# Selective scan, head attention and two top-two expert layers with normalisation

A Trainium2 kernel in raw Bass, and a series of changes to it. Each change is traced through the code, then its result is given.

The kernel processes 4096 tokens in 8 groups of 512: a normalisation and a selective scan, a first expert layer, then a second normalisation stage, attention heads and a second expert layer. The tensor, vector, scalar, gpsimd and sync engines each run their own instruction stream, and explicit semaphores order every shared buffer; `Steps` orders dependent instructions within one engine. For each expert layer, gpsimd scatters token rows into 72 blocks of 128 slots in `slots_dram`, and sync loads the blocks into a four-deep ring `xrow`. The tensor, scalar and vector engines pass each block through `xrT`, `ph`, `hid` and `po` into `res`, interleaved with the scan or the heads, and gpsimd scatters `res` into `res_dram`. Sync then loads both results of every token into `decay`, and `combine` adds them to `x` with the weights in `topw`.

## The inputs

The reference program's inputs, by name, type and shape:

~~~text
L0_attn_x: float32 [16, 256, 128]
L0_attn_A_log: float32 [128, 16]
L0_attn_D_param: float32 [128]
L0_attn_W_bc: float32 [128, 32]
L0_attn_W_dt: float32 [128, 64]
L0_attn_W_dtproj: float32 [64, 128]
L0_attn_b_dtproj: float32 [128]
L0_ffn_gate_w: float32 [8, 128]
L0_ffn_w1: float32 [8, 128, 512]
L0_ffn_b1: float32 [8, 512]
L0_ffn_w2: float32 [8, 512, 128]
L0_ffn_b2: float32 [8, 128]
L1_attn_W_Q: float32 [128, 128]
L1_attn_W_K: float32 [128, 128]
L1_attn_W_V: float32 [128, 128]
L1_ffn_gamma: float32 [128]
L1_ffn_beta: float32 [128]
L1_ffn_Wg: float32 [8, 128]
L1_ffn_bg: float32 [8]
L1_ffn_W1: float32 [8, 512, 128]
L1_ffn_b1: float32 [8, 512]
L1_ffn_W2: float32 [8, 128, 512]
L1_ffn_b2: float32 [8, 128]
~~~

## The kernel

This version passes the check below. Parts that the changes do not touch are left out, as marked.

~~~python
from contextlib import ExitStack, contextmanager
import concourse.bass as bass
from concourse import mybir
ALU = mybir.AluOpType
ACT = mybir.ActivationFunctionType
AX_X = mybir.AxisListType.X
F32, F16, BF16 = mybir.dt.float32, mybir.dt.float16, mybir.dt.bfloat16
I32, U32 = mybir.dt.int32, mybir.dt.uint32
P = 128
SEQ, SLEN, D = 16, 256, 128
NTOK = SEQ * SLEN
TILES = NTOK // P
GROUPS = 8
TG = TILES // GROUPS
GC = TG * P
NS = 16
RANK = 64
NE = 8
HID = 512
HC = HID // P
HEADS, HD = 16, 8
LN_EPS = 1e-5
TOP_EPS = (1e-9, 1e-8)
BLOCKS = 72
FIRST = 2
BPG = BLOCKS // (GROUPS - FIRST)
ROWF = 2 * D + 2
XR = 4
assert BLOCKS >= 2 * TILES + NE - 1 and BPG % XR == 0
class Steps:
    def __init__(self, eng, sem):
        self.eng, self.sem, self.n, self.off = eng, sem, 0, 0
    def done(self, ins):
        ins.then_inc(self.sem, 1)
        self.n += 1
    def wait(self):
        self.eng.wait_ge(self.sem, self.off + self.n)
    def seq(self, ins):
        self.done(ins)
        self.wait()
    @contextmanager
    def loop(self, first, end, per):
        n0 = self.n
        with self.eng.Fori(first, end) as i:
            self.off = (i - first) * per
            yield i
        assert self.n == n0 + per, (self.n - n0, per)
        self.n, self.off = n0 + per * (end - first), 0
def hold_of(eng, held):
    return lambda: eng.sem_inc(held, 1)
def build(nc, a, out):
    ctx = ExitStack()
    with ctx:
        def sb(name, shape, dt=F32):
            return ctx.enter_context(nc.sbuf_tensor(name, shape, dt))
        def ps(name, shape, dt=F32):
            return ctx.enter_context(nc.psum_tensor(name, shape, dt))
        def sem(name):
            return ctx.enter_context(nc.semaphore(name))
        def dram(name, shape, dt):
            return nc.dram_tensor(name, shape, dt, kind="Internal").ap()
        slots_dram = [dram(f"slots{l}", [BLOCKS * P, ROWF], F16) for l in range(2)]
        NRES = 2 * NTOK
        res_dram = [dram(f"results{l}", [NRES, D], F32) for l in range(2)]
        x = sb("x", [P, TILES, D])
        xT = sb("xT", [P, NTOK])
        big = sb("big", [P, NTOK])
        parts = sb("parts", [P, NTOK], BF16)
        rows = sb("rows", [P, TILES, ROWF], F16)
        decay = sb("decay", [P, NS, GC])
        work = sb("work", [P, 8, GC])
        w1h = sb("w1h", [P, 2 * NE * HID], F16)
        w1l = sb("w1l", [P, 2 * NE * HID], F16)
        w2h = sb("w2h", [P, 2 * NE * HID], F16)
        w2l = sb("w2l", [P, 2 * NE * HID], F16)
        xrow = sb("xrow", [P, XR, ROWF], F16)
        xrT = sb("xrT", [P, 2, 2 * D], F16)
        hid = sb("hid", [P, 2, HID])
# ... lines 79 to 134 left out
        s_xT = sem("s_xT")
        s_lg, s_lgout = sem("s_lg"), sem("s_lgout")
        s_bc, s_parts = sem("s_bc"), sem("s_parts")
        s_low, s_lowout = sem("s_low"), sem("s_lowout")
        s_pre = sem("s_pre")
        s_soft = sem("s_soft")
        s_delta = sem("s_delta")
        s_mask, s_rank = sem("s_mask"), sem("s_rank")
        s_expin, s_expout = sem("s_expin"), sem("s_expout")
        s_topw = sem("s_topw")
        s_slot = sem("s_slot")
        s_bb, s_cb = sem("s_bb"), sem("s_cb")
        s_bx = sem("s_bx")
        s_a = sem("s_a")
        s_scan = sem("s_scan")
        s_prod = sem("s_prod")
        s_ysum = sem("s_ysum")
        s_yT, s_yTT = sem("s_yT"), sem("s_yTT")
        s_att = sem("s_att")
        s_xr, s_xrout = sem("s_xr"), sem("s_xrout")
        s_l1, s_gelu, s_hl = sem("s_l1"), sem("s_gelu"), sem("s_hl")
        s_l2, s_res = sem("s_l2"), sem("s_res")
        s_x1 = sem("s_x1")
        s_add = sem("s_add")
# ... lines 159 to 171 left out
        gb = parts_f[:, 3 * D:5 * D].rearrange("p (k d) -> p k d", k=2)
        fill = xrow[:, 0, :]
        tmp_a = hid_h[:, :, :].rearrange("p r c -> p (r c)").bitcast(F32)
        tmp_b = hid_l[:, :, :].rearrange("p r c -> p (r c)").bitcast(F32)
        yT = work[:, 7, :]
        xTg = work[:, 6, :]
        fill_id = fill[:, :].bitcast(I32)[:, D:D + 1]
        work_all = work[:, :, :].rearrange("p a c -> p (a c)")
        xn = work_all.rearrange("p (t c) -> p t c", c=D)
        x_all = x[:, :, :].rearrange("p t c -> p (t c)")
        xf = big[:, :].rearrange("p (t c) -> p t c", t=TILES)
        logits_all = logits[:, :, :].rearrange("p t k -> p (t k)")
        low = res[:, :, :].rearrange("p r c -> p (r c)")[0:RANK, :]
        product = decay_all.rearrange("p (k t c) -> p k t c", k=2, t=TG)
        SMALL = 13
        def ids_of(r):
            return xrow[:, r, :].bitcast(I32)[:, D:D + 1]
        def group(g):
            return bass.ds(g * GC, GC)
        def tile(g, t):
            return bass.ds(g * GC + t * P, P)
        def col(i):
            return bass.ds(i, 1)
        def blockno(l, g, j):
            return (g - FIRST) * BPG + (j + l * BLOCKS)
        def turn(l, g, j):
            return (g - FIRST) * (BPG // XR) + (j // XR + l * (BLOCKS // XR))
        def expert(e, g, j):
            return e.value_load(eid[0:1, col((g - FIRST) * BPG + j)], min_val=0, max_val=NE - 1)
        @block.sync
        def _(e):
            e.dma_start(x[:, :, :], a["x"].rearrange("(t p) d -> p t d", p=P)).then_inc(s_x, 16)
            small = [(wbc[:, 32 * q:32 * q + 32], a["W_bc"]) for q in range(3)]
            small += [(wdt[:, :], a["W_dt"]), (wdp[:, :], a["W_dtproj"]), (gate[:, 0, :], a["gate_0"]),
                      (gate[:, 1, :], a["gate_1"]), (cols[:, 0:1], a["b_dt"]),
                      (cols[:, 1:2], a["D_param"]), (cols[:, 2:2 + NS], a["A_log"]),
                      (b1[:, 0:NE * HC], a["b1_0"]), (b1[:, NE * HC:2 * NE * HC], a["b1_1"]),
                      (bgate[:, :], a["bg"].to_broadcast([P, NE]))]
            assert len(small) == SMALL
            for dst, src in small:
                e.dma_start(dst, src).then_inc(s_small, 16)
            for i in range(2 * NE):
                l, n = i // NE, i % NE
                if i >= 8:
                    e.wait_ge(s_wlo, i - 7)
                e.dma_start(stage[:, i % 8, 0:HID], a[f"w1_{l}"][n]).then_inc(s_stage[i % 8], 16)
                e.dma_start(stage[:, i % 8, HID:2 * HID], a[f"w2_{l}"][n]).then_inc(s_stage[i % 8], 16)
            e.wait_ge(s_const, 1)
            for l in range(2):
                e.dma_start(slots_dram[l].rearrange("(b p) c -> p b c", p=P),
                            fill[:, :].unsqueeze(1).to_broadcast([P, BLOCKS, ROWF])).then_inc(s_zeroed[l], 16)
            for l in range(2):
                e.wait_ge(s_disp[l], 16 * 2 * TILES)
                e.dma_start(b2, a[f"b2_{l}"].to_broadcast([P, NE * D])).then_inc(s_b2, 16)
                with e.Fori(FIRST, GROUPS) as g:
                    for j in range(BPG):
                        e.wait_ge(s_sent[j % XR], turn(l, g, j) * 16)
                        e.dma_start(xrow[:, j % XR, :], slots_dram[l][bass.ds(blockno(0, g, j) * P, P), :])\
                            .then_inc(s_row[j % XR], 16)
                for r in range(XR):
                    e.wait_ge(s_sent[r], 16 * (l + 1) * (BLOCKS // XR))
                e.wait_ge(s_att, (l + 1) * GROUPS)
                if l == 0:
                    for dst, src in ((wqkv, a["wqkv"]), (gb[:, 0, :], a["gamma"].to_broadcast([P, D])),
                                     (gb[:, 1, :], a["beta"].to_broadcast([P, D]))):
                        e.dma_start(dst, src).then_inc(s_late, 16)
                with e.Fori(0, GROUPS // 2) as pair:
                    for par in range(2):
                        gg = pair * 2
                        e.wait_ge(s_x1, gg + (par + 1 + l * GROUPS))
                        for k in range(2):
                            e.dma_start(decay[:, 2 * par + k, :].rearrange("p (t c) -> p t c", t=TG),
                                        res_dram[l][bass.ds((gg + par) * GC + k * NTOK, GC), :].rearrange(
                                            "(t p) c -> p t c", p=P)).then_inc(s_back[par], 16)
        @block.gpsimd
        def _(e):
            st = Steps(e, s_pool)
            hold = hold_of(e, s_held[0])
            e.memset(ones[:, :], 1.0).then_inc(s_ones, 1)
            e.memset(idf[:, :], 0.0)
            e.memset(idh[:, :], 0.0)
            e.memset(upper[:, :], 1.0)
            e.memset(pick[:, :], 0.0)
            e.iota(count_i[:, :], pattern=[[1, BLOCKS]], base=0, channel_multiplier=0)
            st.seq(e.memset(fill[:, :], 0.0))
            e.affine_select(out=idf[:, :], in_=idf[:, :], compare_op=ALU.not_equal, fill=1.0, base=0,
                            pattern=[[-1, P]], channel_multiplier=1)
            e.affine_select(out=idh[:, :], in_=idh[:, :], compare_op=ALU.not_equal, fill=1.0, base=0,
                            pattern=[[-1, P]], channel_multiplier=1)
            e.affine_select(out=upper[:, :], in_=upper[:, :], compare_op=ALU.is_gt, fill=0.0, base=0,
                            pattern=[[1, P]], channel_multiplier=-1)
            e.iota(fill_id, pattern=[[0, 1]], base=NRES, channel_multiplier=0)
            for q in range(3):
                st.seq(e.affine_select(out=pick[:, :], in_=pick[:, :], compare_op=ALU.not_equal, fill=1.0,
                                       base=-32 * q, pattern=[[-1, 2 * NS]], channel_multiplier=1))
            e.memset(eid[:, :], 0).then_inc(s_const, 1)
            for i in range(2 * NE):
                e.wait_ge(s_whi, i + 1)
                sl = slice(i * HID, (i + 1) * HID)
                e.tensor_tensor(w1l[:, sl], stage[:, i % 8, 0:HID], w1h[:, sl], ALU.subtract)
                e.tensor_tensor(w2l[:, sl], stage[:, i % 8, HID:2 * HID], w2h[:, sl], ALU.subtract).then_inc(s_wlo, 1)
            for l in range(2):
                if l == 1:
                    with e.Fori(0, GROUPS) as g:
                        e.wait_ge(s_xn, g + (GROUPS + 1))
                        hold()
                        e.tensor_tensor(x_all[:, group(g)], x_all[:, group(g)], work_all[:, group(g)],
                                        ALU.add).then_inc(s_add, 1)
                    e.wait_ge(s_late, 48)
                    with st.loop(0, GROUPS, 1) as g:
                        gt = xf[:, bass.ds(g * TG, TG), :]
                        e.wait_ge(s_xf, g + 1)
                        hold()
                        st.seq(e.tensor_tensor(gt, gt, gb[:, 0:1, :].to_broadcast([P, TG, D]), ALU.mult))
                        hold()
                        e.tensor_tensor(gt, gt, gb[:, 1:2, :].to_broadcast([P, TG, D]), ALU.add).then_inc(s_gb, 1)
                st.seq(e.iota(rows_id, pattern=[[P, TILES]], base=0, channel_multiplier=1))
                e.wait_ge(s_zeroed[l], 16)
                e.wait_ge(s_slot, l + 1)
                for k in range(2):
                    for t in range(TILES):
                        e.indirect_dma_start(slots_dram[l], bass.IndirectOffsetOnAxis(slot[:, k, t:t + 1], 0),
                                             rows[:, t, :], None).then_inc(s_disp[l], 16)
                    if k == 0:
                        e.wait_ge(s_disp[l], 16 * TILES)
                        st.seq(e.iota(rows_id, pattern=[[P, TILES]], base=NTOK, channel_multiplier=1))
                with e.Fori(FIRST, GROUPS) as g:
                    for j in range(BPG):
                        e.wait_ge(s_res, blockno(l, g, j) + 1)
                        hold()
                        e.indirect_dma_start(res_dram[l], bass.IndirectOffsetOnAxis(ids_of(j % XR), 0),
                                             res[:, j % XR, :], None, bounds_check=NRES - 1,
                                             oob_is_err=False).then_inc(s_sent[j % XR], 16)
        @block.scalar
        def _(e):
            st = Steps(e, s_act)
            hold = hold_of(e, s_held[1])
            e.wait_ge(s_small, 16 * SMALL)
            e.activation(avec[:, :], cols[:, 2:2 + NS], ACT.Exp).then_inc(s_aexp, 1)
            def rstd_of(n):
                e.wait_ge(s_var, n)
                st.seq(e.activation(ntmp[:, :], vare[:, :], ACT.Ln))
                e.activation(rstd[:, :], ntmp[:, :], ACT.Exp, scale=-0.5).then_inc(s_rstd, 1)
            def gate_exp(n):
                e.wait_ge(s_expin, n)
                e.activation(logits_all, logits_all, ACT.Exp).then_inc(s_expout, 1)
            rstd_of(1)
            with st.loop(0, GROUPS, 2) as g:
# ... lines 320 to 322 left out
                e.wait_ge(s_low, g + 1)
                e.copy(low, pb[0:RANK, 3, :]).then_inc(s_lowout, 1)
                e.wait_ge(s_pre, g + 1)
                st.seq(e.activation(tmp_a[:, :], ph[:, :], ACT.Abs, bias=cols[:, 0:1]))
# ... lines 327 to 335 left out
            def decays(g):
                for n in range(NS):
                    e.wait_ge(s_scan, g * NS + (n + 1))
                    hold()
                    e.activation(decay[:, n, :], big[:, group(g)], ACT.Exp, scale=avec[:, n:n + 1]).then_inc(s_a, 1)
            def block_in(l, g, j):
                e.wait_ge(s_xr, blockno(l, g, j) + 1)
                e.copy(xrT[:, j % 2, :], px[:, :]).then_inc(s_xrout, 1)
            def block_gelu(l, g, j):
                en = expert(e, g, j)
                e.wait_ge(s_l1, blockno(l, g, j) + 1)
                hold()
                for c in range(HC):
                    ins = e.activation(hid[:, j % 2, c * P:(c + 1) * P], ph[:, c * P:(c + 1) * P], ACT.Gelu,
                                       bias=b1[:, col(en * HC + (l * NE * HC + c))])
                ins.then_inc(s_gelu, 1)
            def blocks(l, g):
                block_in(l, g, 0)
                for j in range(BPG):
                    if j + 1 < BPG:
                        block_in(l, g, j + 1)
                    block_gelu(l, g, j)
# ... lines 358 to 360 left out
            with e.Fori(0, FIRST) as g:
                decays(g + 1)
            with e.Fori(FIRST, GROUPS - 1) as g:
                blocks(0, g)
                decays(g + 1)
            blocks(0, GROUPS - 1)
            rstd_of(2)
            with e.Fori(0, GROUPS) as g:
                e.wait_ge(s_xnT, g + (GROUPS + 1))
                hold()
                e.copy(xT[:, group(g)], py[:, :]).then_inc(s_xT, 1)
            rstd_of(3)
            with e.Fori(0, GROUPS) as g:
                e.wait_ge(s_xnT, g + (2 * GROUPS + 1))
                e.wait_ge(s_lg, g + GROUPS)
                e.copy(tmp_a[:, :], py[:, :]).then_inc(s_xT, 1)
            gate_exp(2)
            def head_input(g):
                e.wait_ge(s_qkv, g)
                hold()
                e.copy(xTg, xT[:, group(g)]).then_inc(s_xg, 1)
            def head_exps(g):
                e.wait_ge(s_qkv, g + 1)
                e.copy(work[:, 2, :].rearrange("p (t c) -> p t c", t=TG), pb[:, :, 2 * D:3 * D]).then_inc(s_v, 1)
                for k in range(2):
                    e.wait_ge(s_qks, g * 2 + (k + 1))
                    e.activation(work[:, k, :], work[:, k, :], ACT.Exp).then_inc(s_qke, 1)
            e.wait_ge(s_topw, 2)
            with e.Fori(0, FIRST) as g:
                head_input(g)
                head_exps(g)
            with e.Fori(FIRST, GROUPS) as g:
                head_input(g)
                head_exps(g)
                blocks(1, g)
            with e.Fori(0, GROUPS) as g:
                e.wait_ge(s_x1, g + (GROUPS + 3))
                e.dma_start(out[bass.ds(g * GC, GC), :].rearrange("(t p) d -> p t d", p=P),
                            x[:, bass.ds(g * TG, TG), :]).then_inc(s_out, 16)
            e.wait_ge(s_out, 16 * GROUPS)
        @block.tensor
        def _(e):
            e.wait_ge(s_const, 1)
            e.wait_ge(s_small, 16 * SMALL)
            def to_channels(src, g):
                for t in range(TG):
                    ins = e.transpose(py[:, t * P:(t + 1) * P], src[:, tile(g, t)], idf[:, :])
                ins.then_inc(s_xnT, 1)
            def gate_logits(l, g, src):
                e.wait_ge(s_lgout, g + l * GROUPS)
                for t in range(TG):
                    ins = e.matmul(po[:, t * NE:(t + 1) * NE], src[:, tile(g, t)] if l == 0 else
                                   src[:, t * P:(t + 1) * P], gate[:, l, :], start=True, stop=True)
                ins.then_inc(s_lg, 1)
            def ranks(l):
                e.wait_ge(s_mask, l + 1)
                e.matmul(pb[:, 0, 0:TILES * NE], upper[:, :], mask[:, :], start=True, stop=True)
                e.matmul(pb[:, 1, 0:TILES * NE], ones[:, :], mask[:, :], start=True, stop=True).then_inc(s_rank, 1)
            for g in range(GROUPS):
                e.wait_ge(s_xn, g + 1)
# ... lines 421 to 423 left out
                e.wait_ge(s_parts, g)
                e.matmul(pb[0:96, 2, :], wbc[:, :], xT[:, group(g)], start=True, stop=True).then_inc(s_bc, 1)
                e.matmul(pb[0:RANK, 3, :], wdt[:, :], xT[:, group(g)], start=True, stop=True).then_inc(s_low, 1)
                e.wait_ge(s_lowout, g + 1)
                e.wait_ge(s_delta, g)
                e.matmul(ph[:, :], wdp[:, :], low, start=True, stop=True).then_inc(s_pre, 1)
            ranks(0)
            e.wait_ge(s_slot, 1)
            def spread(g, n, bank, ready, c):
                e.matmul(pb[:, bank, :], pick[:, c + n:c + n + 1].to_broadcast([96, P]), parts[0:96, group(g)],
                         start=True, stop=True).then_inc(ready, 1)
            def b_row(g, n):
                if n >= 2:
                    e.wait_ge(s_bx, g * NS + (n - 1))
                spread(g, n, n % 2, s_bb, 0)
            def c_row(g, n):
                if n >= 2:
                    e.wait_ge(s_prod, g * NS + (n - 1))
                spread(g, n, 2 + n % 2, s_cb, NS)
            def y_sum(g, n):
                e.wait_ge(s_prod, g * NS + (n + 1))
                if n == 0:
                    e.wait_ge(s_att, g)
                e.matmul(py[:, :], idf[:, :], work[:, 4 + n % 2, :], start=(n == 0), stop=(n == NS - 1))\
                    .then_inc(s_ysum, 1)
            def block_turn(l, g, j):
                e.wait_ge(s_row[j % XR], turn(l, g, j) * 16 + 16)
                e.wait_ge(s_xrout, blockno(l, g, j))
                for k in range(2):
                    ins = e.transpose(px[:, k * D:(k + 1) * D], xrow[:, j % XR, k * D:(k + 1) * D], idh[:, :])
                ins.then_inc(s_xr, 1)
            def block_up(l, g, j):
                en = expert(e, g, j)
                e.wait_ge(s_xrout, blockno(l, g, j) + 1)
                e.wait_ge(s_gelu, blockno(l, g, j))
                xh, xl = xrT[:, j % 2, 0:D], xrT[:, j % 2, D:2 * D]
                for c in range(HC):
                    at = bass.ds(en * HID + (l * NE * HID + c * P), P)
                    o = ph[:, c * P:(c + 1) * P]
                    e.matmul(o, w1h[:, at], xh, start=True, stop=False)
                    e.matmul(o, w1h[:, at], xl, start=False, stop=False)
                    ins = e.matmul(o, w1l[:, at], xh, start=False, stop=True)
                ins.then_inc(s_l1, 1)
            def block_down(l, g, j):
                en = expert(e, g, j)
                e.wait_ge(s_hl, blockno(l, g, j) + 1)
                e.wait_ge(s_res, blockno(l, g, j))
                for c in range(HC):
                    at = bass.ds(en * HID + (l * NE * HID + c * P), P)
                    hh, hl = hid_h[:, j % 2, c * P:(c + 1) * P], hid_l[:, j % 2, c * P:(c + 1) * P]
                    e.matmul(po[:, 0:D], hh, w2h[:, at], start=(c == 0), stop=False)
                    e.matmul(po[:, 0:D], hh, w2l[:, at], start=False, stop=False)
                    ins = e.matmul(po[:, 0:D], hl, w2h[:, at], start=False, stop=(c == HC - 1))
                ins.then_inc(s_l2, 1)
            def blocks_at(l, g, i):
                if 3 <= i < 3 + BPG:
                    block_down(l, g, i - 3)
                if 1 <= i < 1 + BPG:
                    block_up(l, g, i - 1)
                if i < BPG:
                    block_turn(l, g, i)
            def scan_group(g, with_blocks):
                b_row(g, 0)
                for n in range(NS):
                    if n + 1 < NS:
                        b_row(g, n + 1)
                    c_row(g, n)
                    if n >= 2:
                        y_sum(g, n - 2)
                    if with_blocks:
                        blocks_at(0, g, n)
                y_sum(g, NS - 2)
                y_sum(g, NS - 1)
                e.wait_ge(s_yT, g + 1)
                for t in range(TG):
                    ins = e.transpose(py[:, t * P:(t + 1) * P], yT[:, t * P:(t + 1) * P], idf[:, :])
                ins.then_inc(s_yTT, 1)
            with e.Fori(0, FIRST) as g:
                scan_group(g, False)
            with e.Fori(FIRST, GROUPS) as g:
                scan_group(g, True)
            for g in range(GROUPS):
                e.wait_ge(s_xn, g + (GROUPS + 1))
# ... lines 507 to 514 left out
            ranks(1)
            e.wait_ge(s_slot, 2)
            e.wait_ge(s_late, 48)
            def head_products(g):
                e.wait_ge(s_qks, g * 2)
                e.wait_ge(s_v, g)
                e.wait_ge(s_xg, g + 1)
                for t in range(TG):
                    ins = e.matmul(pb[:, t, 0:3 * D], xTg[:, t * P:(t + 1) * P], wqkv[:, :], start=True, stop=True)
                ins.then_inc(s_qkv, 1)
            def head_sum(g):
                e.wait_ge(s_p1, g + 1)
                o = py[:, 0:TG * HD * HD].rearrange("p (t c) -> p t c", t=TG)
                for h in range(HEADS):
                    ins = e.matmul(o, idf[:, :], product[:, 0, :, h * HD * HD:(h + 1) * HD * HD],
                                   start=(h == 0), stop=(h == HEADS - 1))
                ins.then_inc(s_tsum, 1)
# ... lines 532 to 541 left out
        def _(e):
# ... lines 543 to 546 left out
            def stats_of(src, g):
                for t in range(TG):
                    ins = e.bn_stats(stats[:, bass.ds(g * TG + t, 1), :].rearrange("p a c -> p (a c)"),
                                     src[:, tile(g, t)])
                return ins
            def moments(n):
# ... lines 553 to 559 left out
                e.scalar_tensor_tensor(out=vare[:, :], in0=ntmp[:, :], scalar=0.25, in1=vare[:, :],
                                       op0=ALU.mult, op1=ALU.add).then_inc(s_var, 1)
                e.wait_ge(s_rstd, n)
                st.seq(e.tensor_tensor(ntmp[:, :], rstd[:, :], rstd[:, :], ALU.mult))
# ... lines 564 to 566 left out
            def normalise(dst, src, g):
                for t in range(TG):
                    ins = e.tensor_scalar(dst[:, tile(g, t)], src[:, tile(g, t)],
                                          mean[:, col(g * TG + t)],
                                          rstd[:, col(g * TG + t)], ALU.subtract, ALU.mult)
                return ins
            def split_rows(src, g):
                hi, lo = (rows[:, bass.ds(g * TG, TG), k * D:(k + 1) * D] for k in range(2))
                s3 = src[:, bass.ds(g * TG, TG), :]
                hold()
                st.seq(e.tensor_copy(hi, s3))
                st.done(e.tensor_tensor(lo, s3, hi, ALU.subtract))
            def route(l):
                full, scratch = [P, TILES, NE], [0]
                def place(n):
                    scratch[0] += n
                    return work_all[:, scratch[0] - n:scratch[0]]
                def tk(v):
                    return v.rearrange("p (t k) -> p t k", t=TILES)
# ... lines 586 to 622 left out
                for k, chosen in enumerate((first, second)):
                    st.seq(e.tensor_tensor(spare, chosen, dest, ALU.mult))
                    st.seq(e.tensor_reduce(slotf[:, k, :], spare, AX_X, ALU.add))
                st.seq(e.tensor_copy(slot[:, :, :], slotf))
# ... lines 627 to 629 left out
                st.seq(e.tensor_reduce(hit[0:1, :], hits3, AX_X, ALU.add))
                e.tensor_scalar(eid[:, :], hit[0:1, :], float(NE - 1), None, ALU.min).then_inc(s_slot, 1)
                e.wait_ge(s_expout, l + 1)
                e.tensor_reduce(sums, logits[:, :, :], AX_X, ALU.add)
                st.seq(e.tensor_tensor(spare, second, logits[:, :, :], ALU.mult))
                st.seq(e.tensor_reduce(second_e, spare, AX_X, ALU.add))
                st.seq(e.scalar_tensor_tensor(out=sums, in0=sums, scalar=TOP_EPS[l], in1=second_e,
                                              op0=ALU.mult, op1=ALU.add))
                st.seq(e.tensor_scalar(sums, sums, 1.0, None, ALU.add))
                st.seq(e.reciprocal(topw[:, 0, :], sums))
                e.tensor_tensor(topw[:, 1, :], topw[:, 0, :], second_e, ALU.mult).then_inc(s_topw, 1)
                e.wait_ge(s_topw, l + 1)
            def combine(l, pair, par):
                g = pair * 2 + par
                e.wait_ge(s_back[par], pair * 32 + (32 + l * 16 * GROUPS))
                for k in range(2):
                    for t in range(TG):
                        at = x_all[:, tile(g, t)]
                        ins = e.scalar_tensor_tensor(out=at, in0=decay[:, 2 * par + k, t * D:(t + 1) * D],
                                                     scalar=topw[:, k, col(g * TG + t)], in1=at,
                                                     op0=ALU.mult, op1=ALU.add)
                    if k == 0:
                        st.seq(ins)
                ins.then_inc(s_x1, 1)
                e.wait_ge(s_x1, g + (3 + l * GROUPS))
# ... lines 655 to 661 left out
            e.wait_ge(s_aexp, 1)
            e.tensor_scalar(avec[:, :], avec[:, :], -1.0, None, ALU.mult).then_inc(s_avec, 1)
            with st.loop(0, GROUPS, 2) as g:
                normalise(work_all, x_all, g).then_inc(s_xn, 1)
                e.wait_ge(s_xn, g + 1)
                split_rows(xn, g)
            with st.loop(0, GROUPS, 6) as g:
                e.wait_ge(s_lg, g + 1)
                hold()
                e.tensor_copy(logits[:, bass.ds(g * TG, TG), :],
                              po[:, 0:TG * NE].rearrange("p (t k) -> p t k", t=TG)).then_inc(s_lgout, 1)
                e.wait_ge(s_bc, g + 1)
                hold()
# ... lines 675 to 689 left out
            def block_split(l, g, j):
                e.wait_ge(s_gelu, blockno(l, g, j) + 1)
                st.seq(e.tensor_copy(hid_h[:, j % 2, :], hid[:, j % 2, :]))
                e.tensor_tensor(hid_l[:, j % 2, :], hid[:, j % 2, :], hid_h[:, j % 2, :], ALU.subtract).then_inc(s_hl, 1)
            def block_out(l, g, j):
                en = expert(e, g, j)
                e.wait_ge(s_l2, blockno(l, g, j) + 1)
                e.wait_ge(s_sent[j % XR], turn(l, g, j) * 16)
                e.tensor_tensor(res[:, j % XR, :], po[:, 0:D], b2[:, bass.ds(en * D, D)], ALU.add).then_inc(s_res, 1)
            def blocks_at(l, g, i):
                if 2 <= i < 2 + BPG:
                    block_split(l, g, i - 2)
                if 4 <= i < 4 + BPG:
                    block_out(l, g, i - 4)
            def scan_group(g, with_blocks):
                dx = work[:, 6, :]
                st.seq(e.tensor_tensor(dx, big[:, group(g)], xT[:, group(g)], ALU.mult))
                def drive(n):
                    e.wait_ge(s_bb, g * NS + (n + 1))
                    if n >= 2:
                        e.wait_ge(s_scan, g * NS + (n - 1 + NS))
                    e.tensor_tensor(work[:, n % 2, :], dx, pb[:, n % 2, :], ALU.mult).then_inc(s_bx, 1)
                def scan(n):
                    e.wait_ge(s_a, g * NS + (n + 1))
                    e.wait_ge(s_bx, g * NS + (n + 1))
                    if n >= 2:
                        e.wait_ge(s_prod, g * NS + (n - 1))
                    for h in range(GC // SLEN):
                        sl = slice(h * SLEN, (h + 1) * SLEN)
                        ins = e.tensor_tensor_scan(work[:, 2 + n % 2, sl], decay[:, n, sl], work[:, n % 2, sl],
                                                   0.0, ALU.mult, ALU.add)
                    ins.then_inc(s_scan, 1)
                def weigh(n):
                    e.wait_ge(s_cb, g * NS + (n + 1))
                    e.wait_ge(s_scan, g * NS + (n + 1 + NS))
                    if n >= 2:
                        e.wait_ge(s_ysum, g * NS + (n - 1))
                    e.tensor_tensor(work[:, 4 + n % 2, :], work[:, 2 + n % 2, :], pb[:, 2 + n % 2, :],
                                    ALU.mult).then_inc(s_prod, 1)
                drive(0)
                for n in range(NS):
                    if n + 1 < NS:
                        drive(n + 1)
                    scan(n)
                    if n >= 1:
                        weigh(n - 1)
                    if with_blocks:
                        blocks_at(0, g, n)
                weigh(NS - 1)
                e.wait_ge(s_ysum, g * NS + NS)
                e.scalar_tensor_tensor(out=yT, in0=xT[:, group(g)], scalar=cols[:, 1:2], in1=py[:, :],
                                       op0=ALU.mult, op1=ALU.add).then_inc(s_yT, 1)
                e.wait_ge(s_yTT, g + 1)
                e.tensor_tensor(x_all[:, group(g)], x_all[:, group(g)], py[:, :], ALU.add).then_inc(s_att, 1)
            e.wait_ge(s_b2, 16)
            with st.loop(0, FIRST, 1) as g:
# ... lines 746 to 762 left out
            with st.loop(0, GROUPS, 2) as g:
                e.wait_ge(s_gb, g + 1)
                split_rows(xf, g)
            with e.Fori(0, GROUPS) as g:
                e.wait_ge(s_lg, g + (GROUPS + 1))
                e.tensor_tensor(logits[:, bass.ds(g * TG, TG), :],
                                po[:, 0:TG * NE].rearrange("p (t k) -> p t k", t=TG),
                                bgate[:, :].unsqueeze(1).to_broadcast([P, TG, NE]), ALU.add).then_inc(s_lgout, 1)
            e.wait_ge(s_lgout, 2 * GROUPS)
            e.wait_ge(s_add, GROUPS)
            route(1)
            q_, k_, v_, t_, o_ = (work[:, i, :] for i in range(5))
            qmax, kmax, qsum, ksum = (work[:, 5, i * 64:i * 64 + n] for i, n in enumerate((64, 32, 64, 32)))
            def heads_at(g, i):
                psq = pb[:, :, 0:D].rearrange("p t (h d) -> p t h d", d=HD)
                psk = pb[:, :, D:2 * D].rearrange("p t (h d) -> p t d h", d=HD)
                if i == 0:
                    e.wait_ge(s_v, g + 1)
                    e.tensor_reduce(qmax.rearrange("p (t h) -> p t h", t=TG), psq, AX_X, ALU.max)
                    st.seq(e.tensor_reduce(kmax.rearrange("p (t d) -> p t d", t=TG), psk, AX_X, ALU.max))
                    e.tensor_tensor(q_.rearrange("p (t h d) -> p t h d", t=TG, d=HD), psq,
                                    qmax.rearrange("p (t h) -> p t h", t=TG).unsqueeze(3).to_broadcast(
                                        [P, TG, HEADS, HD]), ALU.subtract).then_inc(s_qks, 1)
                    e.tensor_tensor(k_.rearrange("p (t h d) -> p t h d", t=TG, d=HD),
                                    pb[:, :, D:2 * D].rearrange("p t (h d) -> p t h d", d=HD),
                                    kmax.rearrange("p (t d) -> p t d", t=TG).unsqueeze(2).to_broadcast(
                                        [P, TG, HEADS, HD]), ALU.subtract).then_inc(s_qks, 1)
                if i == 1:
                    e.wait_ge(s_qke, g * 2 + 2)
                    e.tensor_reduce(qsum, q_.rearrange("p (c d) -> p c d", d=HD), AX_X, ALU.add)
                    st.seq(e.tensor_reduce(ksum.rearrange("p (t d) -> p t d", t=TG),
                                           k_.rearrange("p (t h d) -> p t d h", t=TG, d=HD), AX_X, ALU.add))
                    e.reciprocal(qsum, qsum)
                    st.seq(e.reciprocal(ksum, ksum))
                if 2 <= i < 2 + TG:
                    t = i - 2
                    full = [P, HEADS, HD, HD]
                    kt = k_[:, t * D:(t + 1) * D].rearrange("p (h d) -> p h d", d=HD).unsqueeze(3).to_broadcast(full)
                    vt = v_[:, t * D:(t + 1) * D].rearrange("p (h d) -> p h d", d=HD).unsqueeze(2).to_broadcast(full)
                    ins = e.tensor_tensor(product[:, 0, t, :].rearrange("p (h d c) -> p h d c", d=HD, c=HD),
                                          kt, vt, ALU.mult)
                    if t == TG - 1:
                        ins.then_inc(s_p1, 1)
                if i == 8:
                    e.wait_ge(s_tsum, g + 1)
                    st.seq(e.tensor_tensor(t_[:, 0:TG * HD * HD].rearrange("p (c d) -> p c d", d=HD),
                                           py[:, 0:TG * HD * HD].rearrange("p (c d) -> p c d", d=HD),
                                           ksum.unsqueeze(2).to_broadcast([P, TG * HD, HD]), ALU.mult))
                if 8 <= i < 8 + TG:
                    t = i - 8
# ... lines 813 to 819 left out
                if i == 8 + TG:
# ... lines 821 to 824 left out
                    st.seq(e.tensor_tensor(o3, o3, qsum.unsqueeze(2).to_broadcast([P, TG * HEADS, HD]), ALU.mult))
                    e.tensor_tensor(x_all[:, group(g)], x_all[:, group(g)], o_, ALU.add).then_inc(s_att, 1)
            e.wait_ge(s_b2, 32)
            with st.loop(0, FIRST, 10) as g:
# ... lines 829 to 837 left out
def kernel(**inputs):
# ... lines 839 to 843 left out
    def columns(b):
        return b.reshape(NE, HC, P).transpose(2, 0, 1).reshape(P, NE * HC)
# ... lines 846 to 860 left out
    aps = {k: nc.dram_tensor("in_" + k, w.shape, mybir.dt.from_np(w.dtype), kind="ExternalInput").ap()
           for k, w in arrays.items()}
    out = nc.dram_tensor("out", [NTOK, D], F32, kind="ExternalOutput").ap()
# ... lines 864 to 867 left out
~~~

## The check

Each version is built for the chip and then run in the instruction-level simulator with its race detector on. The run must end, and the outputs must be finite and agree with the reference within bounds. A version can fail by a data race (a PSUM bank conflict among them), a semaphore race, a deadlock, NaN or inf, wrong values, a read of memory that it has not written, or a refusal by the build. The simulator fills memory that was never written with NaN and refuses most reads of bytes that still belong to an earlier tile.

## Change 1, to the kernel above

~~~diff
--- before.py
+++ after.py
@@ -260,7 +260,7 @@
                             pattern=[[-1, P]], channel_multiplier=1)
             e.affine_select(out=upper[:, :], in_=upper[:, :], compare_op=ALU.is_gt, fill=0.0, base=0,
                             pattern=[[1, P]], channel_multiplier=-1)
-            e.iota(fill_id, pattern=[[0, 1]], base=NRES, channel_multiplier=0)
+            e.iota(fill_id, pattern=[[0, 1]], base=2 * NTOK, channel_multiplier=1)
             for q in range(3):
                 st.seq(e.affine_select(out=pick[:, :], in_=pick[:, :], compare_op=ALU.not_equal, fill=1.0,
                                        base=-32 * q, pattern=[[-1, 2 * NS]], channel_multiplier=1))
~~~

The change gives each partition its own filler row number, `2 * NTOK` plus the partition index, where `fill_id` held `NRES` in every partition. Two things are to be checked: whether every filler number lies above `NRES - 1`, so that the scatter into `res_dram` drops it, and whether the new `iota` into `fill_id` completes before `s_const` lets the sync engine copy `fill` into `slots_dram`.

`fill_id` is int32 column `D` of `fill`, and the new `iota` writes 8192 + p into partition p, so the numbers run from 8192 to 8319. The broadcast into `slots_dram` puts partition p's row at row p of every block, and the load into `xrow` returns it to partition p. `NRES` is still 8192, so `bounds_check=NRES - 1` is 8191, and `oob_is_err=False` drops every filler. Routed rows carry 0 to 4095 and 4096 to 8191 from the two `rows_id` lines, all within the bound.

`st.seq(e.memset(fill[:, :], 0.0))` completes before the `iota` is issued. Three `st.seq` selects into `pick` follow it, then `e.memset(eid[:, :], 0).then_inc(s_const, 1)`. The Trainium skill, page "GPSIMD Engine Reference", says that a core starts an instruction after finishing its share of the previous one, and that completion needs all eight cores. The later completions therefore cover the `iota`, and sync reads `fill` only after `e.wait_ge(s_const, 1)`.

Verdict: it passes the check.

Result: the version passed the check.

## Change 2, to the kernel above

~~~diff
--- before.py
+++ after.py
@@ -476,17 +476,18 @@
                     ins = e.matmul(po[:, 0:D], hl, w2h[:, at], start=False, stop=(c == HC - 1))
                 ins.then_inc(s_l2, 1)
             def blocks_at(l, g, i):
-                if 3 <= i < 3 + BPG:
-                    block_down(l, g, i - 3)
                 if 1 <= i < 1 + BPG:
                     block_up(l, g, i - 1)
                 if i < BPG:
                     block_turn(l, g, i)
+                if 3 <= i < 3 + BPG:
+                    block_down(l, g, i - 3)
             def scan_group(g, with_blocks):
                 b_row(g, 0)
+                b_row(g, 1)
                 for n in range(NS):
-                    if n + 1 < NS:
-                        b_row(g, n + 1)
+                    if n + 2 < NS:
+                        b_row(g, n + 2)
                     c_row(g, n)
                     if n >= 2:
                         y_sum(g, n - 2)
~~~

The change issues `block_down` after `block_up` and `block_turn` on the tensor engine, and runs `b_row` two steps ahead instead of one. Two things are to be checked: whether each `b_row` overwrites its bank of `pb` only after `drive` has read it, and whether `block_split` has read a slot of `hid` before the `block_gelu` two blocks later writes it.

`b_row(g, n)` writes bank `n % 2` of `pb`. For n of 2 or more it waits for `s_bx` at `g * NS + (n - 1)`, which covers `drive(n - 2)`, the bank's last reader, whichever step issues the row. Rows 0 and 1 follow the previous group's `s_yT` wait, or `e.wait_ge(s_slot, 1)` in group 0. The banks are safe.

In group `FIRST`, `block_split` of block 0 reads `hid[:, 0, :]`, and `block_gelu` of block 2 writes it next. That write follows `block_in` of block 3 and the `s_l1` of `block_up` of block 2. Tensor step 3 issues `block_up` of block 2, `block_turn` of block 3, and only then `block_down` of block 0, which holds the `s_hl` wait.

Earlier in step 3, `s_bx` covers `drive(3)` and `s_prod` covers `weigh(1)`. Vector step 2 issues both of these before `block_split` of block 0. The loads for ring slots 2 and 3 wait for zero. Nothing keeps the Gelu from overwriting `hid` while the subtraction into `hid_l` still reads it.

Verdict: it fails with a data race.

Result: the version failed with a data race.

~~~text
RaceCondition: Single-core race (core 0)
WRITE(hid) without proper synchronization with prior op READ(hid) which is DVE instruction #424, but this WRITE is only synchronized with DVE instructions through #422.
Prior Instruction I-7768 : DVE TensorTensor wait:S[s_dve]>=R[DVE_tmp_7765] out=[dt.float16@hid_l_set:[[1024, 128], [1, 512]]] in=[dt.float32@hid_set:[[1024, 128], [1, 512]], dt.float16@hid_h_set:[[1024, 128], [1, 512]]] op=AluOpType.subtract  update:S[s_hl]++1
Current Instruction I-1581 : ACT Activation out=[dt.float32@hid_set:[[1024, 128], [1, 128]]] in=[dt.float32@ph_set:[[512, 128], [1, 128]], dt.float32@b1_set:R[Activation_tmp_1579][[64, 128], [1, 1]], 1, 0] func=ActivationFunctionType.Gelu 
~~~

## Change 3, to the kernel above

~~~diff
--- before.py
+++ after.py
@@ -60,7 +60,7 @@
         def dram(name, shape, dt):
             return nc.dram_tensor(name, shape, dt, kind="Internal").ap()
         slots_dram = [dram(f"slots{l}", [BLOCKS * P, ROWF], F16) for l in range(2)]
-        NRES = 2 * NTOK
+        NRES = 2 * NTOK + P
         res_dram = [dram(f"results{l}", [NRES, D], F32) for l in range(2)]
         x = sb("x", [P, TILES, D])
         xT = sb("xT", [P, NTOK])
~~~

The change adds `P` rows to `res_dram` by raising `NRES`, which also moves the filler number in `fill_id` and the scatter's `bounds_check`. Two things are to be checked: whether the filler number exceeds the new `bounds_check`, so that filler rows are dropped, and whether the sync engine's reads into `decay` touch only rows of `res_dram` that the scatter has written.

`NRES` becomes 2 * 4096 + 128 = 8320. The filler `iota` has `base=NRES` and `channel_multiplier=0`, so every filler row carries 8320, while the scatter's `bounds_check=NRES - 1` is 8319. The filler is one above the bound, and `oob_is_err=False` drops it. Routed rows take their numbers from the two `rows_id` lines, t * 128 + p plus 0 or 4096, hence 0 to 8191, and all pass. Rows 8192 to 8319 of `res_dram` receive nothing.

The loads into `decay` start at `(gg + par) * GC + k * NTOK` and take `GC` rows. `gg + par` runs from 0 to 7 and k is 0 or 1, so the last row read is 7 * 512 + 4096 + 511 = 8191. The added rows are never touched.

Rows 0 to 8191 are numbered by 64 dispatch scatters, 32 for each k. Before any load, sync waits for every `s_sent[r]` to reach `16 * (l + 1) * (BLOCKS // XR)`, which is 18 full completions per slot and layer. Four slots make 72 blocks, so every result has landed.

Verdict: it passes the check.

Result: the version passed the check.
